# A change to a kernel

A Trainium2 kernel in raw Bass for eight cores. Each change is traced through the code before it is run; then its result is given, and at the end why.

## The inputs

From the reference program:

~~~python
kernel_name = 'mk_macaron_d1_jaxref_r2_fcdcc5'
_drawn_inputs = setup_inputs
def setup_inputs(seed: int=0):
    np.random.seed(seed)
    _w = jnp.asarray
    def _L0_attn_setup():
        import jax, jax.numpy as jnp
        import numpy as np
        import math
        B, T, D, H = (2, 1024, 512, 16)
        DH = D // H
        def _rope_tensor(t, dh):
            pos = jnp.arange(t, dtype=jnp.float32)
            angles = pos[:, None] / 10000.0 ** (jnp.arange(0, dh, 2, dtype=jnp.float32) / dh)
            rope = jnp.stack([jnp.cos(angles), jnp.sin(angles)], axis=-1).reshape(t, dh)
            return rope
        def _rotate(x):
            return jnp.stack([-x[..., 1::2], x[..., 0::2]], axis=-1).reshape(x.shape)
        key = jax.random.key(seed)
        k1, k2, k3 = jax.random.split(key, 3)
        x = jax.random.normal(k1, (B, T, D), dtype=jnp.float32)
        Wqkv = jax.random.normal(k2, (3 * D, D), dtype=jnp.float32) * 0.02
        bqkv = jnp.zeros((3 * D,), dtype=jnp.float32)
        Wproj = jax.random.normal(k3, (D, D), dtype=jnp.float32) * 0.02
        bproj = jnp.zeros((D,), dtype=jnp.float32)
        return {'x': x, 'Wqkv': Wqkv, 'bqkv': bqkv, 'Wproj': Wproj, 'bproj': bproj}
    _L0_attn_in = _L0_attn_setup()
    def _L0_ffn_setup():
        import jax, jax.numpy as jnp
        import numpy as np
        D_MODEL = 512
        M = 64
        INNER = 16
        key = jax.random.key(seed)
        ks = jax.random.split(key, 9)
        def init(k, shape, fan_in):
            bound = 1.0 / np.sqrt(fan_in)
            return jax.random.uniform(k, shape, jnp.float32, -bound, bound)
        x = jax.random.normal(ks[0], (16, 2048, D_MODEL), dtype=jnp.float32)
        Win = init(ks[1], (D_MODEL, M), D_MODEL)
        bin_ = init(ks[2], (M,), D_MODEL)
        W1 = init(ks[3], (M, INNER), 1)
        b1 = init(ks[4], (M, INNER), 1)
        W2 = init(ks[5], (M, INNER), INNER)
        b2 = init(ks[6], (M,), INNER)
        Wout = init(ks[7], (M, D_MODEL), M)
        bout = init(ks[8], (D_MODEL,), M)
        return {'x': x, 'Win': Win, 'bin_': bin_, 'W1': W1, 'b1': b1, 'W2': W2, 'b2': b2, 'Wout': Wout, 'bout': bout}
    _L0_ffn_in = _L0_ffn_setup()
    _d = {'L0_attn_x': _L0_attn_in['x'], 'L0_attn_Wqkv': _L0_attn_in['Wqkv'], 'L0_attn_bqkv': _L0_attn_in['bqkv'], 'L0_attn_Wproj': _L0_attn_in['Wproj'], 'L0_attn_bproj': _L0_attn_in['bproj'], 'L0_ffn_Win': _L0_ffn_in['Win'], 'L0_ffn_bin_': _L0_ffn_in['bin_'], 'L0_ffn_W1': _L0_ffn_in['W1'], 'L0_ffn_b1': _L0_ffn_in['b1'], 'L0_ffn_W2': _L0_ffn_in['W2'], 'L0_ffn_b2': _L0_ffn_in['b2'], 'L0_ffn_Wout': _L0_ffn_in['Wout'], 'L0_ffn_bout': _L0_ffn_in['bout']}
    _x0 = _d['L0_attn_x']
    _d['L0_attn_x'] = jax.random.normal(jax.random.fold_in(jax.random.key(seed), 1), (4, 2048, 512), dtype=_x0.dtype)
    del _x0
    return _d
def setup_inputs(seed=0):
    import zlib
    import numpy as np
    out = dict(_drawn_inputs(seed))
    spreads = {'L0_attn_bqkv': (0.0, 0.1), 'L0_attn_bproj': (0.0, 0.1)}
    factors = {'L0_ffn_bin_': 8.0}
    for name, (base, spread) in spreads.items():
        noise = np.random.default_rng([zlib.crc32(name.encode()), seed]).standard_normal(out[name].shape)
        drawn = base * np.exp(spread * noise) if base else spread * noise
        out[name] = jnp.asarray(drawn.astype(out[name].dtype))
    for name, factor in factors.items():
        out[name] = (out[name] * factor).astype(out[name].dtype)
    return out
~~~

## The kernel

This version passes the check below. Parts that the changes do not touch are left out, as marked.

~~~python
from contextlib import ExitStack
import numpy as np
import concourse.bass as bass
from concourse import mybir
F32 = mybir.dt.float32
F32R = mybir.dt.float32r
BF16 = mybir.dt.bfloat16
ALU = mybir.AluOpType
ACT = mybir.ActivationFunctionType
AX_X = mybir.AxisListType.X
P = 128
B, S, D, H = 4, 2048, 512, 16
DH = D // H
CORES = 8
PARTNERS = CORES // B
M, INNER = 64, 16
KC = D // P
GT = 4
GTOK = GT * P
OWN = S // PARTNERS
KG = S // GTOK
QG = OWN // GTOK
HG = 4
NHG = H // HG
NE = M * INNER // P
# ... lines 26 to 32 left out
TURNED = [(j, half) for j in range(GT) for half in range(2) if half == 1 or j in OWN_TILES]
HALVES = len(TURNED)
TURNED_THROUGH = [sum(x[0] <= j for x in TURNED) for j in range(GT)]
TURNED_SLOTS, PARTS_SLOTS = 2, 2
MULS_THROUGH = [2 * n for n in TURNED_THROUGH]
T_USES = [("turn", n, kc) for n in range(2) for kc in range(KC)]
F_USES = [("s",)] + [("hidden", j) for j in range(NE)] + [("inner",)] + [("ffn", j) for j in range(GT)]
Q_USES = [("qkv", j, n) for j in range(GT) for n in range(2) if n > 0 or j in OWN_TILES] + [
    ("qkv", j, 2) for j in range(GT)]
WISH = (6, 6, 0, 6, 0)
class FirstClock:
# ... lines 44 to 49 left out
        self.done = {}
# ... lines 51 to 53 left out
    def bank(self, kind):
        return {"turn": "t", "qkv": "q", "turn_qk": "r"}.get(kind, "f")
    def needs(self, g, x):
        kind, *n = x
        at = {"s": [(g, *T_USES[KC - 1])], "hidden": [(g, "s")], "inner": [(g, "hidden", NE - 1)],
              "ffn": [(g, "inner"), (g - 1, "stats", 1)],
              "qkv": [(g, *T_USES[-1])]}.get(kind, [])
        if kind == "stats":
            at = [(g, "ffn", GT - 1)] if n == [1] else [(g - 2, "norm", 1)]
        elif kind == "norm":
            at = [(g, "stats", *n), (g - 1, "turn", n[0], KC - 1)]
        elif kind == "turn":
            at = [(g, "norm", n[0]), (g - 1, *(Q_USES[-1] if n[0] == 1 else F_USES[0]))]
        elif kind == "qkv" and n[1] < 2:
            at = at + [(g - 1, "rope", n[0])]
        elif kind == "rope":
            at = [(g, "qkv", n[0], 1)]
        elif kind == "turn_qk":
            at = [(g, "rope", TURNED[n[0]][0])]
        ready = max([self.done.get(y, 1e9) for y in at if y[0] >= 0], default=0.0)
# ... lines 74 to 79 left out
    def take(self, g, x):
# ... lines 81 to 99 left out
def first_steps():
# ... lines 101 to 110 left out
    while any(streams):
# ... lines 112 to 114 left out
        clock.take(*x)
        out.append(x)
    return out
def norms_and_projections(nc, sem, small, ps, w, x_in_all, x_mid, q_t, k_t, v_all):
    steps = first_steps()
    turns = [(g, *x) for g, x in steps if x[0] == "turn"]
    turn_at = {x: n for n, x in enumerate(turns)}
# ... lines 122 to 125 left out
    stats, mean_var, var_eps, std, rstd = (small[n] for n in ("stats", "mean_var", "var_eps", "std", "rstd"))
    with ExitStack() as ctx:
        def sb(n, shape, dt=F32):
            return ctx.enter_context(nc.sbuf_tensor("f_" + n, shape, dt))
        hid = sb("hid", [P, NE, GTOK])
        inner = sb("inner", [P, GTOK])
# ... lines 132 to 138 stand in the diff
        rope = sb("rope", [P, 2, GT, 2, 2, DH])
        masks32 = sb("masks32", [P, 2, PARTNERS * P])
        qkv = sb("qkv", [P, GT, 3 * D])
        stage = qkv
        turned_in = sb("turned_in", [P, TURNED_SLOTS, 2 * D])
        products = sb("products", [P, 2, 2 * D])
        qk_parts = sb("qk_parts", [P, PARTS_SLOTS, 2, GTOK], F32R)
        sel32 = products[:, 0, :].rearrange("p (e q) -> p e q", e=NE)
        win32 = products[:, 1, 0:KC * P].rearrange("p (k m) -> p k m", k=KC)
        ps_t, ps_f, ps_q, ps_r = (ps[:, 2 * n:2 * n + 2, :] for n in range(4))
# ... lines 149 to 182 left out
        def sync_part(sp, load_first_operands):
# ... lines 184 to 200 left out
            for dst, src in loads:
                sp.dma_start(dst, src).then_inc(weights_in, 16)
# ... lines 203 to 210 left out
            def store_qk(g, some):
                for h in some:
                    tile, half = TURNED[h]
                    at_tokens = bass.ds(GTOK * g + P * tile if half else P * (GT * g + tile) // PARTNERS, P)
                    sp.wait_ge(r_free, g * HALVES + (R_BANKS + h + 1))
                    for part in range(2):
                        dst = (k_t if half else q_t)[:, part, :, at_tokens]
                        sp.dma_start(dst.rearrange("h p s -> p h s"),
                                     qk_parts[:, h % PARTS_SLOTS, part, :].bitcast(F32).rearrange(
                                         "p (h s) -> p h s", h=NHG)).then_inc(qk_out[h % PARTS_SLOTS], 16)
            def store_v(g):
                sp.wait_ge(q_free, g * len(q_uses) + (Q_BANKS + len(q_uses)))
                sp.dma_start(v_all[tokens(g), :].rearrange("(j p) d -> p j d", p=P),
                             qkv[:, :, 2 * D:3 * D]).then_inc(v_out, 16)
# ... lines 225 to 229 left out
            def reload_x(g):
                half, slot = slot_of(g)
                if g + 2 < KG:
                    sp.wait_ge(x_out[slot], half * 16 + 16)
                    sp.wait_ge(xn_done[1], g * GT + GT)
                    load_x(g + 2, slot)
            def store_x(g):
                _, slot = slot_of(g)
                wait_f_taken(sp, g, ("ffn", GT - 1))
                rows = bass.ds(g * GTOK // PARTNERS, GTOK // PARTNERS)
# ... lines 240 to 254 left out
        def gpsimd_part(pool):
            def rotate(g, j):
                half, slot = slot_of(g)
                if j == 0:
                    pool.wait_ge(rope_in[slot], half * 16 + 16)
                    pool.wait_ge(sel_set, 1)
                pool.wait_ge(q_free, g * len(q_uses) + (Q_BANKS + q_uses.index(("qkv", j, 1)) + 1))
                pool.wait_ge(rope_done, g * GT + (1 + j))
                for n in range(0 if j in OWN_TILES else 1, 2):
                    src = qkv[:, j, n * D:n * D + D].rearrange("p (h t i) -> p h t i", h=H, t=2)
                    for m in range(2):
                        table = rope[:, slot, j, n, m, :].rearrange("p (t i) -> p t i", t=2).unsqueeze(1)
                        dst = products[:, m, n * D:n * D + D].rearrange("p (h t i) -> p h t i", h=H, t=2)
                        pool.tensor_tensor(dst, src if m == 0 else src[:, :, ::-1, :],
                                           table.broadcast_to([P, H, 2, DH // 2]), ALU.mult).then_inc(rope_mul, 1)
# ... lines 270 to 281 left out
        def tensor_part(pe, beside):
# ... lines 283 to 287 left out
            def turn(g, n, kc):
# ... lines 289 to 292 left out
                for j in range(GT):
                    mm = pe.transpose(ps_t[:, use % 2, P * j:P * j + P], xn[:, n, j, P * kc:P * kc + P], ident[:, :])
                mm.then_inc(t_done, 1)
            def inputs(g):
# ... lines 297 to 300 left out
                for kc in range(KC):
                    for w_part, x_part in SPLITS:
                        mm = pe.matmul(ps_f[:, use % 2, :], win[:, w_part, kc, :], xt[:, 0, x_part, kc, :],
                                       start=kc == 0 and (w_part, x_part) == SPLITS[0],
                                       stop=kc == KC - 1 and (w_part, x_part) == SPLITS[-1])
                mm.then_inc(f_done, 1)
# ... lines 307 to 314 left out
            def inner_out(g):
                use = f_uses.index(("inner",))
                wait_f_taken(pe, g, ("hidden", NE - 1))
                pe.wait_ge(weights_in, 16 * N_LOADS)
                wait_f_bank(pe, g, use)
                for j in range(NE):
                    lane = slice(DH * (j % 4), DH * (j % 4) + DH)
                    mm = pe.matmul(ps_f[lane, use % 2, :], w2[:, j, :], hid[:, j, :], start=j < 4, stop=j >= NE - 4)
                mm.then_inc(f_done, 1)
# ... lines 324 to 330 left out
            def project(g, j, n):
# ... lines 332 to 342 left out
                mm.then_inc(q_done, 1)
            def turn_heads(g, h):
# ... lines 345 to 348 left out
                for hg in range(NHG):
                    mm = pe.transpose(ps_r[:, h % 2, P * hg:P * hg + P],
                                      turned_in[:, tile % TURNED_SLOTS, D * half + P * hg:D * half + P * hg + P],
                                      ident[:, :])
                mm.then_inc(r_done, 1)
# ... lines 354 to 359 left out
        def scalar_part(act, beside):
# ... lines 361 to 363 left out
            def feed_forward_weights():
                act.wait_ge(win_in, 32)
                act.copy(win[:, 0, :, :], win32[:, :, :]).then_inc(win_high, 1)
                act.wait_ge(sel_in, 16)
                act.copy(sel[:, :, :], sel32[:, :, :]).then_inc(sel_set, 1)
            def masks():
                act.wait_ge(masks_in, 16)
                act.copy(ident_bf[:, :], ident[:, :]).then_inc(masks_set, 1)
                act.copy(masks_bf[:, :, :], masks32[:, :, :]).then_inc(masks_set, 1)
# ... lines 373 to 375 left out
            def turn(g, n, kc):
                use = turn_at[g, "turn", n, kc]
                act.wait_ge(t_done, T_DONE_CREDIT + use + 1)
                if kc == 0:
                    if n == 0:
                        act.wait_ge(f_done, g * n_f + (F_DONE_CREDIT - n_f + f_uses.index(("s",)) + 1))
                    else:
                        act.wait_ge(q_done, g * len(q_uses) + Q_DONE_CREDIT)
                act.copy(xt[:, n, 0, kc, :], ps_t[:, use % 2, :]).then_inc(t_first, 1)
# ... lines 385 to 400 left out
            def turn_heads(g, h):
# ... lines 402 to 404 left out
                act.copy(qk_parts[:, slot, 0, :], ps_r[:, h % 2, :]).then_inc(r_first, 1)
# ... lines 406 to 415 left out
        def vector_part(dve, beside):
# ... lines 417 to 422 left out
            def statistics(g, n):
                half, slot = slot_of(g)
                def tick(m):
                    dve.wait_ge(ticks[n], g * NORM_TICKS + m)
                if n == 0 and g > 0:
                    dve.wait_ge(x_in[slot], (half + slot) * 16)
# ... lines 429 to 487 left out
            def rotate(g, j):
                dve.wait_ge(rope_mul, g * MULS_THROUGH[-1] + MULS_THROUGH[j])
                before = j - TURNED_SLOTS
                dve.wait_ge(r_done, g * HALVES + R_DONE_CREDIT + TURNED_THROUGH[before]
# ... lines 492 to 496 left out
            def turn_heads(g, h):
                parts = qk_parts[:, h % PARTS_SLOTS, :, :]
# ... lines 499 to 512 left out
        def normalised(eng):
            eng.wait_ge(t_free, T_BANKS + len(turns))
            for owner in f_free:
                eng.wait_ge(f_free[owner], SLOT_CREDIT + KG * f_per[owner])
            for slot in range(2):
                eng.wait_ge(x_out[slot], 16 * (KG // 2))
# ... lines 519 to 521 left out
        def values_stored(eng, groups):
            eng.wait_ge(v_out, V_OUT_CREDIT + 16 * groups)
        def rotated(eng):
            eng.wait_ge(rope_mul, KG * MULS_THROUGH[-1])
        def projected(eng):
            eng.wait_ge(q_free, Q_BANKS + KG * len(q_uses))
        def banks_free(eng):
            eng.wait_ge(q_free, Q_BANKS + KG * len(q_uses))
            eng.wait_ge(r_free, R_BANKS + KG * HALVES)
        def masks_ready(eng):
            eng.wait_ge(masks_set, 2)
        def stored(eng, groups=KG):
# ... lines 534 to 537 left out
        return {"steps": steps, "sync": sync_part, "gpsimd": gpsimd_part, "tensor": tensor_part, "scalar": scalar_part,
                "vector": vector_part, "projected": projected, "normalised": normalised, "rotated": rotated,
                "values_stored": values_stored, "heads_stored": heads_stored, "masks_ready": masks_ready,
                "banks_free": banks_free, "stored": stored}
M_BANKS, ST_BANKS = (0, 1, 2), (3, 4, 5)
Y_BANK, DEN_BANK = 6, 7
PROB_SLOTS, SUM_SLOTS = 4, 2
QUAD = 4
SUM_LAG = 2
ROWS_LAG = 7
# ... lines 548 to 554 stand in the diff
PAIRED = (0, P)
def first_query(g, t):
    return P * max(0, t // PARTNERS - GT * g)
def off_diagonal(g, t):
    return t // PARTNERS < GT * g
def tiles_of(g):
    return range(KEY_TILES * (g + 1))
def adder(hg, g):
    return "vector" if (hg, g) == UNITS[-1] else "gpsimd"
def pieces_of(hg):
    return [(r, r + FT) for r in range(0, GT, FT)] if hg == NHG - 1 else [(0, GT)]
# ... lines 566 to 575 left out
    for n, (hg, g) in enumerate(UNITS):
# ... lines 577 to 616 left out
def attention(nc, sem, steps, before, consts, ps, w, q_t, k_t, v_all, yt_all, memory):
# ... lines 618 to 626 left out
    tile_at = {x: n for n, x in enumerate(tiles)}
# ... lines 628 to 637 left out
    for x in steps:
# ... lines 639 to 642 left out
        elif x[0] == "take":
            sums_before[x] = n_sums
    q_sb, k_sb, v_sb, probs, sums, y_den = (memory[n] for n in ("q_sb", "k_sb", "v_sb", "probs", "sums", "y_den"))
    ident, ident_bf, masks_bf, ones = (consts[n] for n in ("ident", "ident_bf", "masks_bf", "ones"))
    chunk_max, halves, neg_parts = (consts[n] for n in ("chunk_max", "halves", "neg_parts"))
    ones_set = sem("ones_set")
    qk_in = [[sem("qk_in%d_%d" % (a, g)) for g in range(QG)] for a in range(2)]
    v_in = [[sem("v_in%d_%d" % (a, g)) for g in range(QG)] for a in range(2)]
    scored, max_free, rows_taken = sem("scored"), sem("max_free"), sem("rows_taken")
    negated, high_done, high_back, rows_ready = sem("negated"), sem("high_done"), sem("high_back"), sem("rows_ready")
    st_done, exp_done, sums_used = sem("st_done"), sem("exp_done"), sem("sums_used")
    adds_done = {engine: sem("adds_done_" + engine) for engine in ("gpsimd", "vector")}
    tile_used = sem("tile_used")
# ... lines 656 to 662 stand in the diff
        eng.wait_ge(adds_done[adder(hg, g)], nth[adder(hg, g), hg, g, t])
    def add_through(x):
        some = next(s for s in sum_groups(x[1]) if x[2] in s)
        return x[0], x[1], max(x[2], some[1])
    def main_done(eng, hg):
        last = (hg, QG - 1, tiles_of(QG - 1)[-1])
        eng.wait_ge(st_done, nth["st", *last, HG - 1])
        eng.wait_ge(tile_used, tile_at[last] + 1)
    def divided(g, first):
        return [x[2:] for x in steps if x[:2] == ("divide", NHG - 1)].index((g, first)) + 1
    def max_banks_free(eng):
        eng.wait_ge(max_free, count["chunk"])
        eng.wait_ge(rows_taken, count["rows"])
    def y_stored(eng, hg, g):
        n = unit_at[hg, g]
# ... lines 678 to 708 stand in the diff
            sp.dma_start(yt_all[g, hg, :, :], y_den[:, n % 2, 0, :]).then_inc(y_out[n % 2], 16)
        for hg, g in UNITS:
            if g == QG - 1 and hg + 2 < NHG:
                main_done(sp, hg)
                for half in range(QG):
                    load_qk(sp, hg + 2, half)
                    load_v(sp, hg + 2, half)
            if hg < NHG - 1:
# ... lines 717 to 731 stand in the diff
        first = group_of[x]
        some = next(s for s in sum_groups(g) if t in s)
        c0 = first_query(g, t)
        out = sums[:, slot_of_group[first], :, c0:]
        if t == some[1]:
            n = groups.index(first)
            if n >= SUM_SLOTS:
                eng.wait_ge(sums_used, n - SUM_SLOTS + 1)
            source = probs[:, tile_at[hg, g, t - 1] % PROB_SLOTS, :, c0:]
        else:
            wait_adds(eng, hg, g, t - 1)
            source = out
        eng.wait_ge(exp_done, nth["st", hg, g, t, HG - 1])
        eng.tensor_tensor(out, source, probs[:, tile_at[x] % PROB_SLOTS, :, c0:], ALU.add)\
           .then_inc(adds_done[adder(hg, g)], 1)
    def divide(eng, hg, g, first):
# ... lines 748 to 751 left out
        eng.tensor_tensor(y, y, y_den[:, n % 2, 1, P * first:P * end], ALU.mult)\
           .then_inc(last_y_done if hg == NHG - 1 else y_done, 1)
    def wait_max_bank(pe, n):
        if n >= len(M_BANKS):
            user = top_kind[n - len(M_BANKS)]
            pe.wait_ge(max_free if user[0] == "chunk" else rows_taken, nth[user])
    def chunk(pe, hg, g, h, r, c):
        n, a = nth["top", hg, g, h, r, c] - 1, hg % 2
        if h == 0 and r == 0 and c == 0:
            operand_wait(pe, hg, g)
        if n == 0:
            before["normalised"](pe)
            before["masks_ready"](pe)
# ... lines 765 to 773 stand in the diff
        mm.then_inc(scored, 1)
    def rows(pe, hg, g, h):
        n = nth["top", hg, g, h] - 1
        wait_max_bank(pe, n)
        pe.wait_ge(rows_ready, nth["low", hg, g, h])
        for r in range(GT):
            mm = pe.transpose(ps[0:ONES_ROWS, M_BANKS[n % len(M_BANKS)], P * r:P * r + P],
                              neg_parts[:, row_slot[hg, g, h], r, :], ident[:, :])
        mm.then_inc(scored, 1)
    def scores_t(pe, hg, g, t, h):
        n, a = nth["st", hg, g, t, h] - 1, hg % 2
        if n == 0:
            before["banks_free"](pe)
        if t == 0 and h == 0 and (hg, g) in ROWS_SET:
            pe.wait_ge(ones_set, ROWS_SET[hg, g])
        if t == 0:
            pe.wait_ge(rows_taken, nth["rows", hg, g, h])
        if n >= len(ST_BANKS):
# ... lines 792 to 798 stand in the diff
            mm = pe.matmul(out[:, c0:c0 + P], ident_bf[:, :], masks_bf[:, 1, P * partner:P * partner + P],
                           start=False, stop=True)
        mm.then_inc(st_done, 1)
    def products(pe, hg, g, t):
        x, a = (hg, g, t), hg % 2
        if t == 0:
            for half in range(g + 1):
                pe.wait_ge(v_in[a][half], (hg // 2 + 1) * 16)
            if unit_at[hg, g] > 0:
                of = UNITS[unit_at[hg, g] - 1]
                pe.wait_ge(y_taken, nth["take", *of])
        pe.wait_ge(exp_done, nth["st", hg, g, t, HG - 1])
# ... lines 811 to 817 stand in the diff
    def denominators(pe, kind, hg, g, t):
        x = (hg, g, t)
        c0 = first_query(g, t)
        if kind == "sum":
            some = next(s for s in sum_groups(g) if t in s)
            wait_adds(pe, hg, g, some[-1])
            source = sums[:, slot_of_group[x], :, :]
        else:
            source = probs[:, tile_at[x] % PROB_SLOTS, :, :]
        step = (kind, hg, g, t)
        for h in range(HG):
            mm = pe.matmul(ps[DH * h:DH * h + DH, DEN_BANK, c0:GTOK], ones[:, :], source[:, h, c0:GTOK],
                           start=step == den_first[hg, g], stop=step == den_last[hg, g])
        mm.then_inc(sums_used if kind == "sum" else tile_used, 1)
    def tensor_step(pe, kind, *x):
        if kind == "chunk":
            chunk(pe, *x)
        elif kind == "rows":
            rows(pe, *x)
# ... lines 837 to 839 left out
            products(pe, *x)
        elif kind in ("sum", "den"):
            denominators(pe, kind, *x)
    def scalar_step(act, kind, *x):
        if kind == "rows":
# ... lines 845 to 851 stand in the diff
            n, tile = nth["st", hg, g, t, h] - 1, tile_at[hg, g, t]
            if h == 0 and tile >= PROB_SLOTS:
                earlier = tiles[tile - PROB_SLOTS]
                act.wait_ge(tile_used, tile - PROB_SLOTS + 1)
                if earlier in group_of:
                    wait_adds(act, *add_through(earlier))
            c0 = first_query(g, t)
            if n == 0:
                before["projected"](act)
                before["rotated"](act)
            act.wait_ge(st_done, n + 1)
            act.activation(probs[:, tile % PROB_SLOTS, h, c0:GTOK], ps[:, ST_BANKS[n % len(ST_BANKS)], c0:GTOK], ACT.Exp)\
               .then_inc(exp_done, 1)
        elif kind == "take":
            hg, g = x
            n = unit_at[x]
            act.wait_ge(tile_used, tile_at[hg, g, tiles_of(g)[-1]] + 1)
# ... lines 869 to 872 left out
            act.copy(y_den[:, n % 2, 1, :], ps[:, DEN_BANK, :]).then_inc(y_taken, 1)
    def vector_step(dve, kind, *x):
# ... lines 875 to 904 left out
        elif kind == "invert":
            hg, g, r = x
            n = unit_at[hg, g]
            if r == 0:
                dve.wait_ge(y_taken, nth["take", hg, g])
# ... lines 910 to 919 left out
EARLY_FROM = GT // FT
FINAL_STAT_TICKS = 2 * FT + 1
ROWS_OF, TURNED_OF = (0, 0, 0, 1), (0, 1, 0, 2)
# ... lines 923 to 931 left out
def final_steps(f):
    out = [("last_split", f)] + [("proj", f, j) for j in range(FT)]
    out += [("stats", f), ("norm", f)] + [("turn", f, kc) for kc in range(KC)] + [("inputs", f)]
    out += [("hidden", f, j) for j in range(NE)] + [("inner", f)] + [("out", f, j) for j in range(FT)]
    return out
LOAD_AT, BESIDE_AT, BESIDE_PACE = (KG - 1, "qkv", 0, 1), (KG - 1, "turn_qk", 0), 0.7
LEAD, PACE, SLACK = 64, 1.02, 0.1
class Clock:
# ... lines 940 to 945 stand in the diff
        self.max_banks = [0.0] * len(M_BANKS)
        self.st_banks = [0.0] * len(ST_BANKS)
        self.slots = [0.0] * PROB_SLOTS
        self.sum_slots = [0.0] * SUM_SLOTS
        self.final_banks, self.final_uses = {}, {}
        self.tops = self.sts = self.tiles = self.groups = 0
        self.slot_of = {}
    def hold(self, engine, ready, time):
        start = max(self.now[engine], ready)
        self.now[engine] = start + time
        return start + time + self.HOP
    def final_bank(self, x):
        banks = final_banks(x)
        return banks[self.final_uses.get(banks, 0) % len(banks)]
    def at(self, *step):
        return self.done.get(step, 0.0)
    def ready(self, x):
        kind = x[0]
# ... lines 964 to 970 stand in the diff
        if kind == "last_split":
            return self.done.get(("divide", NHG - 1, x[1] // EARLY_FROM, FT * (x[1] % EARLY_FROM)), 1e9)
        if kind == "norm":
            if x[1] >= EARLY_FROM and ("take", *UNITS[-1]) not in self.done:
                return 1e9
            n = had_before(ROWS_OF, x[1])
            return self.at("stats", x[1]) if n is None or ("turn", n, KC - 1) in self.done else 1e9
        if kind == "stats":
            return self.at("proj", x[1], FT - 1)
        if kind == "rows":
            return max(self.max_banks[self.tops % len(M_BANKS)], self.at("low", *x[1:]))
# ... lines 982 to 988 stand in the diff
            if t == 0:
                ready = max(ready, self.now["act"] if UNITS.index((hg, g)) else 0.0)
            return ready
        if kind == "sum":
            some = next(s for s in sum_groups(x[2]) if x[3] in s)
            return self.at("add", x[1], x[2], some[-1])
        if kind == "den":
            return 0.0
        if kind in FINAL_TENSOR_TIME:
            ready = self.final_banks.get(self.final_bank(x), 0.0)
            f = x[1]
            if kind == "early":
                needs = [("split", f // EARLY_FROM, NHG - 2), ("bias", f)]
# ... lines 1002 to 1017 left out
            ready = max([ready] + [self.done.get(y, 1e9) for y in needs])
            return ready
        return None
    def take(self, x):
        kind = x[0]
        done = None
        if kind == "chunk":
            width = chunk_width(*x[2:3], *x[4:6])
# ... lines 1026 to 1032 left out
        elif kind == "rows":
            n = self.tops % len(M_BANKS)
            ready = self.ready(x)
# ... lines 1036 to 1038 left out
        elif kind == "st":
            hg, g, t, h = x[1:]
            width = GTOK - first_query(g, t)
            n = self.sts % len(ST_BANKS)
            ready = self.ready(x)
# ... lines 1044 to 1049 left out
        elif kind == "add":
# ... lines 1051 to 1056 left out
            ready = max(self.at("st", hg, g, t, HG - 1), self.sum_slots[self.done["slot", hg, g, some[0]]])
# ... lines 1058 to 1084 left out
        elif kind == "last_split":
            f = x[1]
            ready = self.at("divide", NHG - 1, f // EARLY_FROM, FT * (f % EARLY_FROM))
# ... lines 1088 to 1090 left out
        elif kind == "stats":
            done = self.hold("dve", self.at("proj", x[1], FT - 1), 1.8)
        elif kind == "norm":
            done = self.hold("dve", self.hold("act", self.at("stats", x[1]), 0.3), 1.9)
        elif kind in FINAL_TENSOR_TIME:
            bank = self.final_bank(x)
            ready = self.ready(x)
            banks = final_banks(x)
            self.final_uses[banks] = self.final_uses.get(banks, 0) + 1
            pe = self.hold("pe", ready, FINAL_TENSOR_TIME[kind])
            if kind in ("turn", "inputs"):
                done = self.hold("dve", self.hold("act", pe, 0.27), 0.33)
            else:
                done = self.hold("act" if kind in ("hidden", "inner") else "dve", pe, 0.35 if kind == "hidden" else 0.6)
            self.final_banks[bank] = done
        self.done[x] = done
    def ready_for_bank(self, x):
        return self.max_banks[(self.tops - 1) % len(M_BANKS)]
# ... lines 1109 to 1115 stand in the diff
    for f in range(FG):
        if f % EARLY_FROM == 0:
            streams["early"] += [("split", f // EARLY_FROM, hg) for hg in range(NHG - 1)]
        streams["early"] += [("bias", f)] + [("early", f, j) for j in range(FT) if f >= EARLY_FROM]
        streams[finals[f]] = final_steps(f)
    n_chunks = sum(x[0] == "chunk" for x in streams["top"])
    whole = sum(tensor_time(x) for x in main)
    out, done, chunks = [], 0.0, 0
    def emit(name):
        nonlocal done, chunks
        x = streams[name].pop(0)
        clock.take(x)
        out.append(x)
        done += tensor_time(x)
        chunks += x[0] == "chunk"
    def open_to(name):
# ... lines 1132 to 1139 left out
        ready = clock.ready(x)
        return -1.0 if ready is None else ready if ready < 1e8 else None
    while any(streams.values()):
        ready = {n: r for n in streams if (r := open_to(n)) is not None}
# ... lines 1144 to 1152 left out
def beside_first(first, steps):
    at = next(n for n, (g, x) in enumerate(first) if (g, *x) == BESIDE_AT)
# ... lines 1155 to 1161 left out
def projection_and_last(nc, sem, att, steps, consts, ps, w, x_mid, yt_all, y_den, memory, out):
# ... lines 1163 to 1172 left out
    bank_of, before = {}, {}
# ... lines 1174 to 1178 left out
        before[x] = last_in.get(bank_of[x])
# ... lines 1180 to 1188 left out
    y_in = [[sem("l_y_in%d_%d" % (n, hg)) for hg in range(NHG - 1)] for n in range(QG)]
    x_in = [sem("l_x_in%d" % n) for n in range(QG)]
# ... lines 1191 to 1215 left out
    def sync_part(sp):
# ... lines 1217 to 1228 left out
        sp.wait_ge(stored, QG * GT * 16)
# ... lines 1230 to 1249 left out
    def tensor_step(pe, kind, *x):
# ... lines 1251 to 1261 left out
        bank = ps[:, bank_of[step], :]
        if kind in ("early", "proj"):
# ... lines 1264 to 1266 left out
            for hg in some:
# ... lines 1268 to 1271 left out
                for y_part, w_part in SPLITS:
                    mm = pe.matmul(bank[:, :], (y_high, y_low)[y_part][n][:, hg, P * tile:P * tile + P],
                                   w_proj[:, w_part, hg, :], start=hg == some[0] and (y_part, w_part) == SPLITS[0],
                                   stop=hg == some[-1] and (y_part, w_part) == SPLITS[-1])
        elif kind == "turn":
# ... lines 1277 to 1279 left out
            for j in range(FT):
                mm = pe.transpose(bank[:, P * j:P * j + P], xn[ROWS_OF[f]][:, j, P * kc:P * kc + P], ident[:, :])
        elif kind == "inputs":
            taken_from(pe, ("turn", f, KC - 1))
            for kc in range(KC):
                for w_part, x_part in SPLITS:
                    mm = pe.matmul(bank[:, 0:FTOK], win[:, w_part, kc, :], xt[TURNED_OF[f]][:, x_part, kc, :],
                                   start=kc == 0 and (w_part, x_part) == SPLITS[0],
                                   stop=kc == KC - 1 and (w_part, x_part) == SPLITS[-1])
        elif kind == "hidden":
# ... lines 1290 to 1292 left out
            mm = pe.matmul(bank[:, 0:FTOK], sel[:, j, :], s_parts[TURNED_OF[f]][:, :], start=True, stop=True)
        elif kind == "inner":
            taken_from(pe, ("hidden", f, NE - 1))
            for j in range(NE):
                lane = slice(DH * (j % 4), DH * (j % 4) + DH)
                mm = pe.matmul(ps[lane, bank_of[step], 0:FTOK], w2[:, j, :], hid[ROWS_OF[f]][:, j, :], start=j < 4,
                               stop=j >= NE - 4)
        elif kind == "out":
# ... lines 1301 to 1303 left out
            mm = pe.matmul(bank[:, :], inner[TURNED_OF[f]][:, P * j:P * j + P], w_out[:, :], start=True, stop=True)
        mm.then_inc(used, 1)
    def scalar_step(act, kind, *x):
        step = (kind, *x)
        if kind == "w_proj":
            kc, = x
            act.wait_ge(w_in, 32)
            act.copy(w_proj[:, 0, kc, :], w_stage[:, kc, :]).then_inc(w_high, 1)
        elif kind == "split":
            n, hg = x
            act.wait_ge(y_in[n][hg], 16)
            act.copy(y_high[n][:, hg, :], y_low[n][:, hg, :].bitcast(F32)).then_inc(split_high, 1)
        elif kind == "last_split":
# ... lines 1317 to 1319 left out
            act.copy(y_high[n][:, NHG - 1, columns(f)],
                     y_den[:, att["unit_at"][NHG - 1, n] % 2, 0, columns(f)]).then_inc(last_split_high, 1)
# ... lines 1322 to 1327 left out
        elif kind == "turn":
# ... lines 1329 to 1335 left out
            act.copy(xt[TURNED_OF[f]][:, 0, kc, :], ps[:, bank_of[step], 0:FTOK]).then_inc(turned_high, 1)
# ... lines 1337 to 1357 left out
    def vector_step(dve, kind, *x):
# ... lines 1359 to 1373 left out
        elif kind == "last_split":
            some = columns(f)
            dve.wait_ge(last_split_high, nth["last_split", f])
            dve.tensor_tensor(y_low[n][:, NHG - 1, some], y_den[:, att["unit_at"][NHG - 1, n] % 2, 0, some],
                              y_high[n][:, NHG - 1, some].bitcast(F32), ALU.subtract).then_inc(last_split_low, 1)
# ... lines 1379 to 1424 left out
def macaron_block(nc, x, w, out):
    x_mid = nc.dram_tensor("x_mid", (OWN, D), F32).ap()
    q_t = nc.dram_tensor("q_t", (NHG, 2, P, OWN), F32).ap()
    k_t = nc.dram_tensor("k_t", (NHG, 2, P, S), F32).ap()
    v_all = nc.dram_tensor("v_all", (S, D), F32).ap()
    yt_all = nc.dram_tensor("yt_all", (QG, NHG, P, GTOK), F32).ap()
    with ExitStack() as ctx:
        def sem(name):
            return ctx.enter_context(nc.semaphore(name))
        def tensors(stack, **shapes):
            return {n: stack.enter_context(nc.sbuf_tensor("s_" + n, shape, dt)) for n, (shape, dt) in shapes.items()}
        consts = tensors(
            ctx, ident=([P, P], F32), sel=([P, NE, P], F32R), win=([P, 2, KC, P], F32R), b_in=([P, 1], F32),
            w1=([P, NE], F32), b1=([P, NE], F32), w2=([P, NE, DH], F32), b2=([P, 1], F32), w_out=([P, D], F32),
            stats=([P, 2, GT, 6], F32), mean_var=([P, 2, GT, 2], F32), var_eps=([P, 2, GT], F32), std=([P, 2, GT], F32),
            rstd=([P, 2, 4, GT], F32), ident_bf=([P, P], BF16), masks_bf=([P, 2, PARTNERS * P], BF16),
            ones=([P, DH], F32), chunk_max=([P, 2, GT, KG], F32),
            halves=([P, 2, GT, 2], F32), neg_parts=([P, 2, GT, ONES_ROWS], F32))
# ... lines 1443 to 1454 stand in the diff
            with ExitStack() as stage:
                late |= tensors(stage, w_stage=([P, KC, D], F32))
            late |= tensors(part, y_low1=([P, NHG, GTOK], F32R))
        with ExitStack() as part:
            late |= tensors(part, y_high0=([P, NHG, GTOK], F32R), y_low0=([P, NHG, GTOK], F32R), x0=([P, GT, D], F32),
                            x1=([P, GT, D], F32), y_high1=([P, NHG, GTOK], F32R), xn0=([P, FT, D], F32),
                            xt0=([P, 2, KC, FTOK], F32R), s_parts0=([P, FTOK], F32R), inner0=([P, FTOK], F32),
                            s_parts1=([P, FTOK], F32R), inner1=([P, FTOK], F32), xn1=([P, FT, D], F32),
                            xt2=([P, 2, KC, FTOK], F32R), s_parts2=([P, FTOK], F32R), inner2=([P, FTOK], F32),
                            hid1=([P, NE, FTOK], F32))
        with ExitStack() as part:
            late |= tensors(part, hid0=([P, NE, FTOK], F32), xt1=([P, 2, KC, FTOK], F32R))
# ... lines 1467 to 1469 left out
        att = attention(nc, sem, steps, first, consts, ps, w, q_t, k_t, v_all, yt_all, memory)
        last = projection_and_last(nc, sem, att, steps, consts, ps, w, x_mid, yt_all, memory["y_den"], late, out)
# ... lines 1472 to 1538 left out
        np.arange(0, DH, 2, dtype=np.float32) / np.float32(DH))
# ... lines 1540 to 1546 left out
def kernel(L0_attn_x, L0_attn_Wqkv, L0_attn_bqkv, L0_attn_Wproj, L0_attn_bproj, L0_ffn_Win, L0_ffn_bin_, L0_ffn_W1,
# ... lines 1548 to 1559 left out
    for m in range(M):
        row = INNER * (m % 8)
# ... lines 1562 to 1577 left out
    for core in range(CORES):
        batch, part = divmod(core, PARTNERS)
# ... lines 1580 to 1586 left out
    parts = np.stack([np.asarray(r["out"]) for r in result.results]).reshape(B, PARTNERS, OWN, D)
    return parts.swapaxes(1, 2).reshape(B, S, D)
~~~

## The check

Each version is built for the chip and then run in the instruction-level simulator with its race detector on. The run must end, and the outputs must be finite and agree with the reference within bounds. A version can fail by a data race, a semaphore race, a deadlock, NaN or inf, wrong values, a read of memory that it has not written, or a refusal by the build. The simulator fills memory that was never written with NaN and refuses most reads of bytes that still belong to an earlier tile.

## Change 1, to the kernel above

~~~diff
--- before.py
+++ after.py
@@ -132,7 +132,7 @@
         s_parts = sb("s_parts", [P, GTOK], F32R)
         xn = sb("xn", [P, 2, GT, D])
         x_sb = sb("x_sb", [P, 2, GT, D])
-        assert HG * (S + OWN) <= (NE + 2) * GTOK + 4 * GT * D
+        assert 2 * HG * (S + OWN) // QG + KEY_TILES * P <= (NE + 2) * GTOK + 4 * GT * D
         w_mm = sb("w_mm", [P, 2, KC, 3 * D], F32R)
         xt = sb("xt", [P, 2, 2, KC, GTOK], F32R)
         bias = sb("bias", [P, 3 * D])
@@ -548,7 +548,7 @@
 ONES_ROWS = 2
 Q_ROWS = 3 * DH + ONES_ROWS
 KEY_TILES = PARTNERS * GT
-UNITS = [(hg, g) for hg in range(NHG) for g in range(QG)]
+UNITS = [(hg, g) for g in range(QG) for hg in range(2)] + [(hg, g) for hg in range(2, NHG) for g in range(QG)]
 FT = 2
 FTOK = FT * P
 FG = OWN // FTOK
@@ -656,7 +656,7 @@
     y_taken, inverted = sem("y_taken"), sem("inverted")
     y_done, last_y_done = sem("y_done"), sem("last_y_done")
     y_out = [sem("y_out0"), sem("y_out1")]
-    ROWS_SET = {(0, 0): 2, (0, 1): 3, (1, 0): 4}
+    ROWS_SET = {u: 2 + n for n, u in enumerate(UNITS) if u[0] < 2}
     def operand_wait(eng, hg, g):
         eng.wait_ge(qk_in[hg % 2][g], (hg // 2 + 1) * 6 * 16)
     def wait_adds(eng, hg, g, t):
@@ -678,31 +678,30 @@
         eng.wait_ge(y_out[n % 2], 16 * (n // 2 + 1))
     def load_qk(sp, hg, g):
         a = hg % 2
-        for tile, source, parts, n_tok in ((k_sb[a], k_t, (0, 1, 0), S // QG), (q_sb[a], q_t, (0, 0, 1), GTOK)):
+        for tile, source, parts, n_tok in ((k_sb[a][g], k_t, (0, 1, 0), S // QG), (q_sb[a][g], q_t, (0, 0, 1), GTOK)):
             for n, part in enumerate(parts):
                 src = source[hg, part, :, bass.ds(g * n_tok, n_tok)]
-                sp.dma_start(tile[DH * n:DH * n + DH, :, g * n_tok:g * n_tok + n_tok].bitcast(F32),
+                sp.dma_start(tile[DH * n:DH * n + DH, :, :].bitcast(F32),
                              src.rearrange("(h d) s -> d h s", h=HG)).then_inc(qk_in[a][g], 16)
     def load_v(sp, hg, g):
         a, n_tok = hg % 2, S // QG
         src = v_all[bass.ds(g * n_tok, n_tok), hg * P:hg * P + P]
-        sp.dma_start(v_sb[a][:, g * KEY_TILES:(g + 1) * KEY_TILES, :],
-                     src.rearrange("(j p) c -> p j c", p=P)).then_inc(v_in[a][g], 16)
+        sp.dma_start(v_sb[a][g][:, :, :], src.rearrange("(j p) c -> p j c", p=P)).then_inc(v_in[a][g], 16)
     def load_first_operands(sp):
         before["normalised"](sp)
         before["heads_stored"](sp, KG // QG)
         load_qk(sp, 0, 0)
+        load_qk(sp, 1, 0)
+        before["values_stored"](sp, KG // QG)
+        load_v(sp, 0, 0)
     def sync_part(sp, load_last_weights):
         before["projected"](sp)
-        before["values_stored"](sp, KG // QG)
-        load_v(sp, 0, 0)
+        load_v(sp, 1, 0)
         before["stored"](sp)
-        load_qk(sp, 0, 1)
-        load_v(sp, 0, 1)
+        for hg in range(2):
+            load_qk(sp, hg, 1)
+            load_v(sp, hg, 1)
         load_last_weights(sp)
-        for g in range(QG):
-            load_qk(sp, 1, g)
-            load_v(sp, 1, g)
         def store(hg, g):
             n = unit_at[hg, g]
             sp.wait_ge(y_done, n + 1)
@@ -717,15 +716,12 @@
                 store(hg, g)
     def gpsimd_start(pool):
         pool.memset(ones[:, :], 1.0).then_inc(ones_set, 1)
-        before["normalised"](pool)
         for g in range(QG):
-            pool.wait_ge(ones_set, 1 + g)
-            keys = slice(g * S // QG, (g + 1) * S // QG)
-            pool.memset(k_sb[0][3 * DH:Q_ROWS, :, keys].bitcast(F32), 1.0).then_inc(ones_set, 1)
-        before["projected"](pool)
-        pool.wait_ge(ones_set, 1 + QG)
-        pool.memset(k_sb[1][3 * DH:Q_ROWS, :, :].bitcast(F32), 1.0).then_inc(ones_set, 1)
-        pool.wait_ge(ones_set, 2 + QG)
+            before["normalised" if g == 0 else "projected"](pool)
+            for a in range(2):
+                pool.wait_ge(ones_set, 1 + 2 * g + a)
+                pool.memset(k_sb[a][g][3 * DH:Q_ROWS, :, :].bitcast(F32), 1.0).then_inc(ones_set, 1)
+        pool.wait_ge(ones_set, 1 + 2 * QG)
         before["stored"](pool)
     def add(eng, hg, g, t):
         x = (hg, g, t)
@@ -765,9 +761,9 @@
         wait_max_bank(pe, n)
         width, diagonal = chunk_width(g, r, c), c == chunks_of(g, r) - 1
         bank = ps[:, M_BANKS[n % len(M_BANKS)], :]
-        row = GTOK * g + P * r
-        mm = pe.matmul(bank[:, 0:width], q_sb[a][0:3 * DH, h, row:row + P],
-                       k_sb[a][0:3 * DH, h, GTOK * c:GTOK * c + width], start=True, stop=not diagonal)
+        keys = GTOK * (c % (KEY_TILES // GT))
+        mm = pe.matmul(bank[:, 0:width], q_sb[a][g][0:3 * DH, h, P * r:P * r + P],
+                       k_sb[a][c * GT // KEY_TILES][0:3 * DH, h, keys:keys + width], start=True, stop=not diagonal)
         if diagonal:
             mm = pe.matmul(bank[:, width - PARTNERS * P:width], ident_bf[:, :], masks_bf[:, 0, :],
                            start=False, stop=True)
@@ -792,7 +788,8 @@
             pe.wait_ge(exp_done, n - len(ST_BANKS) + 1)
         c0, diagonal = first_query(g, t), not off_diagonal(g, t)
         out = ps[:, ST_BANKS[n % len(ST_BANKS)], :]
-        mm = pe.matmul(out[:, c0:GTOK], k_sb[a][:, h, P * t:P * t + P], q_sb[a][:, h, GTOK * g + c0:GTOK * g + GTOK],
+        half, keys = t // KEY_TILES, P * (t % KEY_TILES)
+        mm = pe.matmul(out[:, c0:GTOK], k_sb[a][half][:, h, keys:keys + P], q_sb[a][g][:, h, c0:GTOK],
                        start=True, stop=not diagonal)
         if diagonal:
             partner = t % PARTNERS
@@ -811,7 +808,7 @@
         c0 = first_query(g, t)
         for h in range(HG):
             lane = slice(DH * h, DH * h + DH)
-            mm = pe.matmul(ps[lane, Y_BANK, c0:GTOK], v_sb[a][:, t, lane], probs[:, tile_at[x] % PROB_SLOTS, h, c0:GTOK],
+            mm = pe.matmul(ps[lane, Y_BANK, c0:GTOK], v_sb[a][t // KEY_TILES][:, t % KEY_TILES, lane], probs[:, tile_at[x] % PROB_SLOTS, h, c0:GTOK],
                            start=t == 0, stop=t == tiles_of(g)[-1])
         if x in group_of:
             mm.then_inc(tile_used, 1)
@@ -845,7 +842,7 @@
             hg, g, h = x
             n = nth["top", hg, g, h] - 1
             act.wait_ge(scored, n + 1)
-            act.copy(q_sb[hg % 2][3 * DH:Q_ROWS, h, GTOK * g:GTOK * g + GTOK],
+            act.copy(q_sb[hg % 2][g][3 * DH:Q_ROWS, h, :],
                      ps[0:ONES_ROWS, M_BANKS[n % len(M_BANKS)], :]).then_inc(rows_taken, 1)
         elif kind == "st":
             hg, g, t, h = x
@@ -940,6 +937,8 @@
     LOADED = 12.0
     RELOADED = 10.0
     HOP = 0.25
+    FREED = 22.0
+    LANDED = {(0, 1): 42.0, (1, 1): 56.0}
     def __init__(self):
         self.now = dict.fromkeys(("pe", "act", "dve", "pool"), 0.0)
         self.done = {}
@@ -964,7 +963,7 @@
         if kind == "split":
             return self.done.get(("take", NHG - 2, QG - 1), 1e9) + self.RELOADED
         if kind == "chunk":
-            ready = self.max_banks[self.tops % len(M_BANKS)]
+            ready = max(self.max_banks[self.tops % len(M_BANKS)], self.LANDED.get(x[1:3], 0.0))
             if x[1] >= 2:
                 ready = max(ready, self.done.get(("take", x[1] - 2, QG - 1), 1e9) + self.LOADED)
             return ready
@@ -982,7 +981,7 @@
         if kind == "st":
             hg, g, t, h = x[1:]
             ready = self.st_banks[self.sts % len(ST_BANKS)]
-            return max(ready, self.done.get(("rows", hg, g, h), 1e9)) if t == 0 else ready
+            return max(ready, self.done.get(("rows", hg, g, h), 1e9), self.FREED) if t == 0 else ready
         if kind == "pv":
             hg, g, t = x[1:]
             ready = self.at("st", hg, g, t, HG - 1)
@@ -1109,7 +1108,7 @@
 def all_steps():
     clock = Clock()
     main = main_steps()
-    at = main.index(("take", 0, 0)) + 1
+    at = main.index(("take", 0, 1)) + 1
     main[at:at] = [("w_proj", kc) for kc in range(KC)]
     finals = ["final%d" % f for f in range(FG)]
     streams = {"top": max_steps(), "main": main, "early": []}
@@ -1443,12 +1442,16 @@
         ps = ctx.enter_context(nc.psum_tensor("ps", [P, 8, GTOK], F32))
         first = norms_and_projections(nc, sem, consts, ps, w, x, x_mid, q_t, k_t, v_all)
         with ExitStack() as part:
-            memory = {"q_sb": [], "k_sb": [], "v_sb": []}
-            for a in range(2):
-                t = tensors(part, **{"k%d" % a: ([Q_ROWS, HG, S], F32R), "q%d" % a: ([Q_ROWS, HG, OWN], F32R),
-                                     "v%d" % a: ([P, S // P, P], F32)})
-                for n in "kqv":
-                    memory[n + "_sb"].append(t[n + "%d" % a])
+            memory = {"q_sb": [[], []], "k_sb": [[], []], "v_sb": [[], []]}
+            for g in range(QG):
+                for a in range(2):
+                    t = tensors(part, **{"k%d%d" % (a, g): ([Q_ROWS, HG, S // QG], F32R),
+                                         "q%d%d" % (a, g): ([Q_ROWS, HG, GTOK], F32R)})
+                    for n in "kq":
+                        memory[n + "_sb"][a].append(t["%s%d%d" % (n, a, g)])
+                for a in range(2):
+                    t = tensors(part, **{"v%d%d" % (a, g): ([P, KEY_TILES, P], F32)})
+                    memory["v_sb"][a].append(t["v%d%d" % (a, g)])
             memory |= tensors(part, probs=([P, PROB_SLOTS, HG, GTOK], F32), sums=([P, SUM_SLOTS, HG, GTOK], F32),
                               y_den=([P, 2, 2, GTOK], F32))
             late = tensors(part, w_proj=([P, 2, KC, D], F32R), bias=([P, D], F32))
~~~

### Trace

**Step 1. Hunks in order.**
- The assert gets a new left side: the space that first operands may take under hid, inner, s_parts, xn and x_sb.
- `UNITS` is reordered so that both first head groups run g=0 before g=1.
- `ROWS_SET` is generated from `UNITS`; it is used with `ones_set`.
- `load_qk` and `load_v` write per-half tensors `k_sb[a][g]`, `q_sb[a][g]`, `v_sb[a][g]`. `load_first_operands` also loads (1,0) and v of (0,0); `sync_part` loads the rest.
- `gpsimd_start` does four memsets of k rows 96:98.
- `chunk`, `scores_t`, `products` and the `rows` copy use the new indexing.
- `Clock` gains `FREED` and `LANDED`; the w_proj insertion point moves to take (0,1).
- The attention allocation is reordered: k00 q00 k10 q10 v00 v10, then k01 q01 k11 q11 v01 v11.

**Step 2. Assert and first layout.** Constants: S=2048, OWN=1024, QG=2, GTOK=512, NE=8, KEY_TILES=8. Left: 2·4·3072//2 + 8·128 = 13312. Right: 10·512 + 16·512 = 13312. Equal, so it holds. Addresses in fp32 elements per partition from the base: k00 0–4096, q00 –6144, k10 –10240, q10 –12288, v00 –13312, v10 –14336, k01 –18432, q01 –20480, k11 –24576, q11 –26624, v01 –27648, v11 –28672. The old layout was k0 0–8192, q0 –12288, v0 –14336, k1 –22528, q1 –26624, v1 –28672. The total is the same, so probs, sums, y_den and later tensors do not move.

**Step 3. Are the early loads safe against the first phase?** k00 through v00 lie under 13312, that is, under hid, inner, s_parts, xn and x_sb. `load_first_operands` waits `normalised`, which covers `t_free`, both `f_free` and `x_out`. The DRAM sources are covered by `heads_stored(sp, 2)` and `values_stored(sp, 2)`. v10 starts at 13312, under w_mm, and its load follows `before["projected"](sp)`. The g=1 loads follow `stored`. These loads close on those lines.

**Step 4. Memsets and `ROWS_SET`.** The new map is (0,0):2, (1,0):3, (0,1):4, (1,1):5. The ones memset gives 1; the pool loop then raises 2 (k00), 3 (k10), 4 (k01), 5 (k11), each waiting for the preceding value. g=0 waits `normalised`, g=1 `projected`. Rows 96:98 are disjoint from the DMA rows 0:96. The counts agree.

**Step 5. Indexing.** In `chunk` c=0,1 gives half 0 with keys 0 and 512; c=2,3 gives half 1 with keys 0 and 512. In `scores_t` t=0, 7, 8, 15 gives (0,0), (0,896), (1,0), (1,896). `products` uses the same split. A (0,1) chunk waits only `qk_in[0][1]`, while half 0 was waited for by (0,0), earlier on PE. The `rows` copy writes 512 columns to a 512-wide tensor. All in range.

**Step 6. Reload order.** At (0,1) SP runs `main_done(sp, 0)` and then loads hg 2; at (1,1) it loads hg 3. In the new order (0,1) is still the last user of a=0 among hg 0, and (1,1) of a=1 among hg 1. The semaphore target (2//2+1)·96 = 192 matches two loads per half. No cycle appears: unit (2,0) needs only the load issued after (0,1).

**Step 7. Does anything else share the attention addresses?** Yes. `macaron_block` closes the first `part` and opens another at the same base. The late tensors are unchanged: y_high0 0–2048, y_low0 –4096, x0 –6144, x1 –8192, y_high1 –10240, xn0 –11264, xt0 –13312, s_parts0 –13568, inner0 –13824, s_parts1 –14080, inner1 –14336, then xn1, xt2, s_parts2, inner2, hid1 to 19968.

In the old layout the group ending with inner1 is exactly 14336, precisely the a=0 set k0, q0, v0. That set serves hg 0 and 2 only, and is dead once hg 2 ends. In the new layout the same range also contains k10 (6144–10240), q10 and v10, which hg 3 uses.

**Step 8. Are those late tensors written while hg 3 is live?** The schedule says so. `Clock.ready` opens a split with `self.done.get(("take", NHG - 2, QG - 1), 1e9) + self.RELOADED`, that is 10 after take (2,1), before hg 3 ends. The early stream contains `("split", f // EARLY_FROM, hg) for hg in range(NHG - 1)`, with n=1 included, then `("early", f, j)` for f ≥ 2. The split runs

`act.wait_ge(y_in[n][hg], 16)`
`act.copy(y_high[n][:, hg, :], y_low[n][:, hg, :].bitcast(F32))`

For n=1 its destination is 8192–10240: the second half of k10, heads 2 and 3 of keys 0–1023. hg 3 reads exactly that in `chunk` and in `scores_t` for both (3,0) and (3,1), t=0..7.

**Step 9. Does a wait order them?** The printed wait is on `y_in`, a y load, not on hg 3's scores. PE reads of k10 for (3,·) wait `qk_in[1][·]`, `rows_taken`, `exp_done` and `max_free`, none of which is raised by split or x loads. Some later PE reads may happen to follow ACT's split through `exp_done`; those would read overwritten keys. `scores_t` reads running ahead on PE have no such edge. The x1 load is a DMA into 6144–8192, heads 0 and 1 of k10. Its wait is in lines left out, so its exact timing is unseen.

**Step 10. A second clash.** `norm` holds back only `x[1] >= EARLY_FROM` until the last take, so f=0 and 1 may run beside (3,1), after `divide` (3,0). s_parts0 and inner0 (13312–13824) then land in v10, which `products` (3,1) reads for t<8. The tensors above 14336 belong to f ≥ 2 work or are less clear; no more is needed.

**Step 11. Remaining places.** `FREED` and `LANDED` alter order only. `main.index(("take", 0, 1))` exists. Operand types and start partitions 0, 32, 64 and 96 are unchanged, so the hardware rules raise nothing new.

**Step 12. Weighing.** First-phase reuse, counts and indices close. The late overlay does not: k10 and v10 of hg 3 now lie under y_high1, x1, s_parts0 and inner0, whose writers were guarded for the a=0 half. The expected first report is unordered writes (ACT copy or DMA) against PE reads of k10. The residual doubt is the unseen waits in the last phase. The forecast is a data race.

Verdict before the run: it fails with a data race (chance of passing: 7 in 100).

### Result

The version failed with a data race.

~~~text
RaceCondition: Single-core race (core 0)
WRITE(s_x1) without proper synchronization with prior op READ(s_k10) which is PE instruction #2333, but this WRITE is only synchronized with PE instructions through #2332. The current op is SDMA packets on HWDGE queue of SP (qSPDynamicHW) engines 0,1,2,3,4,5,6,7,8,9,10,11,12,13,14,15 (#154 on engine 0).
Prior Instruction I-3919 :  PE Matmult wait:S[exp_done]>=290 out=[dt.float32@ps_set+2048:[[4096, 128], [1, 512]]] in=[dt.float32r@s_q10_set:[[2048, 98], [1, 512]], dt.float32r@s_k10_set+128:[[4096, 98], [1, 128]]] start_tensor_calc=True stop_tensor_calc=False tile_size=(128, 128) tile_position=(0, 0) 
Current Instruction I-276 :  SP DMACopy out=[dt.float32@s_x1_set:[[2048, 128], [512, 4], [1, 512]]] in=[dt.float32@x_mid_set+262144:[[512, 128], [65536, 4], [1, 512]]] queue=qSPDynamicHW mode=Copy oob_is_err=True cce_op=AluOpType.bypass single_packet=False ant_dge_precooked=True  update:S[l_x_in1]+=16
~~~

## Trying a fix

Steps 7 to 9 found this fault. `s_x1` takes 6144–8192, inside `s_k10`. PE #2333 waits `exp_done` >= 290, so n is 292: tile (3,0,1), head 0. SP's load is ordered only through #2332. Late tensors need space dead after head group 2; `k10` and `q10` held below them, with a=0 next, supply it.

~~~diff
--- before.py
+++ after.py
@@ -1443,14 +1443,11 @@
         first = norms_and_projections(nc, sem, consts, ps, w, x, x_mid, q_t, k_t, v_all)
         with ExitStack() as part:
-            memory = {"q_sb": [[], []], "k_sb": [[], []], "v_sb": [[], []]}
-            for g in range(QG):
-                for a in range(2):
-                    t = tensors(part, **{"k%d%d" % (a, g): ([Q_ROWS, HG, S // QG], F32R),
-                                         "q%d%d" % (a, g): ([Q_ROWS, HG, GTOK], F32R)})
-                    for n in "kq":
-                        memory[n + "_sb"][a].append(t["%s%d%d" % (n, a, g)])
-                for a in range(2):
-                    t = tensors(part, **{"v%d%d" % (a, g): ([P, KEY_TILES, P], F32)})
-                    memory["v_sb"][a].append(t["v%d%d" % (a, g)])
+            shapes = {"k": ([Q_ROWS, HG, S // QG], F32R), "q": ([Q_ROWS, HG, GTOK], F32R),
+                      "v": ([P, KEY_TILES, P], F32)}
+            held = ("k10", "q10")
+            t = {}
+            for n in held + ("k00", "q00", "v00", "k01", "q01", "v01", "v10", "k11", "q11", "v11"):
+                t |= tensors(ctx if n in held else part, **{n: shapes[n[0]]})
+            memory = {n + "_sb": [[t["%s%d%d" % (n, a, g)] for g in range(QG)] for a in range(2)] for n in "kqv"}
             memory |= tensors(part, probs=([P, PROB_SLOTS, HG, GTOK], F32), sums=([P, SUM_SLOTS, HG, GTOK], F32),
                               y_den=([P, 2, 2, GTOK], F32))
~~~

Held `k10` and `q10` fill 0–6144, and a=0 fills 6144–20480, exactly the late tensors through `inner1`. The five first operands still end at 13312; `v10` and `k11` lie in `w_mm`, free at `projected`. The first-part total stays 28672. `xn1` to `hid1` reach 26112 over `v10`, `k11` and `q11`, but serve f=3 only, behind the last divide. The risk is `x1` over `v00`, whose wait is left out; it likely follows `main_done`. Chance of passing: 82 in 100.

The patched version passed the check.

The pass confirms the layout: no race is left between late writers and `k10` or `v10`. The patched version was not run on a chip. The patch cures the fault; it adds no wait and gives up no part of the change. That the x loads likely follow `main_done` was a guess at left-out lines; the pass shows only that `x1` over `v00` and `k01` raises no report. The printed code shows no other place to mend.

## Why change 1 failed

The rule comes from the code's layout and the message: a wait written for one tensor's readers protects another tensor that comes to lie at the same address only if that other tensor's last reader is also done by then. Before the change, 0–14336 held k0, q0 and v0, dead after group 2, and k1 began at 14336. A chip could be harmed: the overview page of the Trainium skill calls unsynchronised concurrent access to the same memory a real hazard, and keys could be overwritten before they are read (not run).

The trace in hindsight. Step 7 decided it: the late range to 14336 had matched the dead a=0 set and now also holds k10, q10 and v10. Recounted, step 8 is a little wide: the splits run for hg 0 to 2, so for n=1 they write 8192–9728 (head 2 and half of head 3); `last_split` fills the rest, after the `divide` of (3,1). The clash it names does not depend on that.

Step 9 left the timing of the x1 load open, since its wait is unprinted; the message settles that this wait does not cover the t=1 read of (3,0). The y_high1 copy of step 8 was not the reported pair, and no run shows it or step 10's clash.

The patched version has neither: y_high1 lies at 14336–16384 inside k01, and s_parts0 to inner1 end at 20480, where v10 starts. Step 12 allowed for "ACT copy or DMA"; it was the DMA.

To carry over. When buffers are reordered, even under an unchanged total, recompute which later-phase tensors share each address, and check that their old release point still covers the last reader of what now lies there.
